# A change to a kernel

A Trainium2 kernel in raw Bass. Each change is traced through the code before it is run; then its result is given, and at the end why.

## The inputs

From the reference program:

~~~python
kernel_name = 'mk_xattn_ffn_d1_seqx_r8_f5f931'
~~~

The reference program's inputs, by name, type and shape:

~~~text
x: float32 [4, 512, 128]
ctx_1024: float32 [4, 77, 128]
L0_xattn_w_q: float32 [128, 128]
L0_xattn_b_q: float32 [128]
L0_xattn_w_kv: float32 [128, 256]
L0_xattn_b_kv: float32 [256]
L0_xattn_w_out: float32 [128, 128]
L0_xattn_b_out: float32 [128]
L0_ffn_gate_w: float32 [8, 128]
L0_ffn_gate_b: float32 [8]
L0_ffn_w1: float32 [8, 128, 176]
L0_ffn_b1: float32 [8, 176]
L0_ffn_w3: float32 [8, 128, 176]
L0_ffn_b3: float32 [8, 176]
L0_ffn_w2: float32 [8, 176, 128]
L0_ffn_b2: float32 [8, 128]
L0_ffn_sw1: float32 [128, 176]
L0_ffn_sb1: float32 [176]
L0_ffn_sw3: float32 [128, 176]
L0_ffn_sb3: float32 [176]
L0_ffn_sw2: float32 [176, 128]
L0_ffn_sb2: float32 [128]
~~~

## The kernel

This version passes the check below. Parts that the changes do not touch are left out, as marked.

~~~python
from contextlib import ExitStack
import concourse.bass as bass
from concourse import mybir
from concourse.alu_op_type import AluOpType as ALU
B, S, D, Z = 4, 512, 128, 77
HEADS, HD = 16, 8
E, HID = 8, 176
P = 128
NT = S // P
HZ = HEADS * Z
NZC = -(-HZ // P)
HZP = NZC * P
HALF = HZ // 2
QUART = HZ // 4
VC = HD + 1
VW_W = HEADS * VC
WIN_HEADS = 11
NFC = -(-(E + 1) * HID // P)
NEC = E * HID // P
FP = NFC * P
BANK = 512
EPS = 1e-5
MASK = 1e12
GW = 96
REP = 3 * Z
CHUNKS = list(range(NEC, NFC)) + list(range(NEC))
assert NEC * P == E * HID
C_ID, C_HM, C_TRI, C_ZM, C_LT = 0, P, P + HEADS, P + HEADS + Z, P + HEADS + Z + NZC * HEADS
C_END = C_LT + E * E
V_BQ, V_BK, V_BV, V_B1, V_B3 = 0, 1, 2, 3, 3 + NFC
V_BO = V_B3 + NFC
V_GB = V_BO + D
V_END = V_GB + E
def build(nc, x, ctx_t, ctx_rep, w_q, w_kv, w_out, gate_wt, w1, w3, w2, b2, vecs, consts, sel_rows, out):
    f32, f32r = mybir.dt.float32, mybir.dt.float32r
    ACT = mybir.ActivationFunctionType
    AX = mybir.AxisListType.X
    st = ExitStack()
    with st:
        def sb(name, cols, dt=f32):
            return st.enter_context(nc.sbuf_tensor(name, [P, cols], dt))
        def bank(name, n=1):
            return st.enter_context(nc.psum_tensor(name, [P, n * BANK], f32))
        def sem(name):
            return st.enter_context(nc.semaphore(name))
# ... lines 46 to 91 left out
        rwt = sb("rwt", S, f32r)
# ... lines 93 to 112 left out
        def tile_of(ap, t):
            return ap[:, t * P:(t + 1) * P]
        def turn_bank(f, g):
            return ps_t if f is not None else (ps_t, ps_u, ps_v)[g]
        def lg_banks(f, half):
            return ps_rby if f is None and half % 2 else ps_lg
        def group(g):
            return range(4 * g, min(4 * g + 4, NZC))
        def routed(n):
            return CHUNKS[n] < NEC
        NSH = NFC - NEC
        def h_slot(n):
            return n % 3 if n else 3
        SPLIT = list(range(3, 8))
        AIDED = [2, 8, 9, 10, 11]
        ALONE = [n for n in range(NFC) if routed(n) and n not in AIDED]
        def before(chunks, n):
            return sum(1 for i in chunks if i < n)
# ... lines 131 to 153 left out
        gate_ready, gchain, gexp_ready, gsub_ready = sem("gate_ready"), sem("gchain"), sem("gexp_ready"), sem("gsub_ready")
        rw_ready, rwt_ps_ready, rwt_ready = (sem(n) for n in ("rw_ready", "rwt_ps_ready", "rwt_ready"))
        u_ready, u_moved = sem("u_ready"), sem("u_moved")
        v_ready, p_ready = sem("v_ready"), sem("p_ready")
        t_ready, rb_ready, pr_ready, h_ready = sem("t_ready"), sem("rb_ready"), sem("pr_ready"), sem("h_ready")
# ... lines 159 to 162 left out
        N_KV_IN, N_ATTN_IN, N_FFN_IN, N_PADS = 3, 3, 10, 12
        def pipeline(engine, first, both, last):
            first()
            with engine.Fori(1, B) as a:
                both(a, a - 1)
            last(B - 1)
        def spread_keys(engine, kb, k, a):
            return engine.tensor_tensor(kb[:, :].rearrange("p (h z) -> p h z", h=HEADS),
                                        k[:, bass.ds(a * Z, Z)].bitcast(f32).unsqueeze(1).broadcast_to([P, HEADS, Z]),
                                        cst[:, C_HM:C_HM + HEADS].unsqueeze(2).broadcast_to([P, HEADS, Z]), ALU.mult)
# ... lines 173 to 196 left out
            def fetch(b):
                sp.wait_ge(vp_ready, 3 * b)
                sp.dma_start(rep_cur[:, :], ctx_rep[:, bass.ds(b * REP, REP)]).then_inc(rep_in, 16)
                sp.wait_ge(ln1_done, b * NT + NT)
                sp.wait_ge(xt_ps_ready, b)
                sp.dma_start(xn1[:, :], x_all[:, bass.ds(b * S, S)]).then_inc(xn1_in, 16)
            def store(b):
                sp.wait_ge(y_moved, b + 2)
                sp.dma_start(out[b, :, :], y_sb[:, :]).then_inc(out_done, 16)
# ... lines 206 to 221 left out
            def rstd_step(out_, in_):
                return pool.tensor_tensor(out_, in_, mhalf[:, 0:in_.shape[1]], ALU.pow)
            def rstd2_step(a):
                pool.wait_ge(ln2_eps, a + 1)
                rstd_step(rstd2[:, :], veps2[:, :]).then_inc(ln2_rstd, 1)
            def keys(a):
                pool.wait_ge(mx_ready, 2 * NT * a + 1)
                spread_keys(pool, kb_hi, k_hi, a).then_inc(kb_ready, 1)
                spread_keys(pool, kb_lo, k_lo, a).then_inc(kb_ready, 1)
            def values(a, g):
                c0, n = group(g)[0], len(group(g))
                pool.wait_ge(v_moved, 3 * a + g + 1)
                pool.tensor_tensor(vw4[:, c0:c0 + n, :, 0:HD],
                                   v_sb[:, c0 * P:(c0 + n) * P].rearrange("p (c h v) -> p c h v", c=n, v=HD),
                                   cst[:, C_ZM + c0 * HEADS:C_ZM + (c0 + n) * HEADS]
                                   .rearrange("p (c h) -> p c h", c=n).unsqueeze(3).broadcast_to([P, n, HEADS, HD]),
                                   ALU.mult).then_inc(vw_ready, 1)
            def weights():
                third = slice(64, 96)
                pool.wait_ge(w_his, 1)
                pool.wait_ge(ln1_rstd, 2)
                pool.tensor_tensor(b2_st[third, :], b2_sb[third, :], b2_st[third, :].bitcast(f32), ALU.subtract).then_inc(w_split, 1)
                pool.wait_ge(w_split, 1)
                for i, (lo, w, hi) in enumerate(((w1_lo, w1_sb, w1_hi), (w3_lo, w3_sb, w3_hi), (w2_lo, w2_sb, w2_hi))):
                    pool.wait_ge(w_his, 2 + i)
                    pool.tensor_tensor(lo[:, :], w[:, :], hi[:, :].bitcast(f32), ALU.subtract).then_inc(w_split, 1)
            def multiply(f, n):
                pool.wait_ge(p_ready, f * NFC + n + 3)
                pool.wait_ge(rb_moved, f * len(AIDED) + before(AIDED, n) + 2)
                pool.wait_ge(h_ready, f * NFC + n - 1)
                pool.tensor_tensor(pr_sb[n % 2][:, :], rb_sb[:, :], p_sb[n % 2][:, :], ALU.mult).then_inc(pr_aided, 1)
            def lower(f, n):
                k = f * NFC + n
                pool.wait_ge(h_hi_ready, f * len(SPLIT) + before(SPLIT, n) + 1)
                pool.wait_ge(down_done, k + 1)
                pool.tensor_tensor(h_lo[n % 3][:, :], h_sb[h_slot(n)][:, :], h_hi[n % 3][:, :].bitcast(f32),
                                   ALU.subtract).then_inc(h_lo_ready, 1)
# ... lines 259 to 277 left out
            def both(a, f):
                keys(a)
                for g in range(3):
                    values(a, g)
                multiply(f, 2)
                for n in SPLIT:
                    lower(f, n)
                multiply(f, 8)
                multiply(f, 9)
                rstd2_step(a)
                multiply(f, 10)
                multiply(f, 11)
            def last(f):
                for n in range(NFC):
                    if n in SPLIT:
                        lower(f, n)
                    if n in AIDED:
                        multiply(f, n)
            pipeline(pool, first, both, last)
        @block.scalar
        def _(act):
# ... lines 299 to 302 left out
            def weights(i):
                if i == 0:
                    act.wait_ge(ffn_in, 16 * N_FFN_IN)
                    act.wait_ge(pads, N_PADS)
                    act.activation(w2_sb[:, NEC * P:FP], w2_sb[:, NEC * P:FP], ACT.Copy, scale=0.5).then_inc(w2_half, 1)
                    act.activation(b2_st[:, :], b2_sb[:, :], ACT.Copy).then_inc(w_his, 1)
                if i == 2:
                    act.wait_ge(w2_half, 1)
                hi, w = ((w1_hi, w1_sb), (w3_hi, w3_sb), (w2_hi, w2_sb), (sel, sel_sb))[i]
                act.activation(hi[:, :], w[:, :], ACT.Copy).then_inc(w_his, 1)
            def normalise_2(a, tiles):
                act.wait_ge(ln2_shift, a)
                for t in tiles:
                    act.activation(tile_of(xn2, t), tile_of(x1, t), ACT.Identity,
                                   bias=nmr2[:, t:t + 1], scale=rstd2[:, t:t + 1]).then_inc(xn2_ready, 1)
            def move_xt(a):
                act.wait_ge(xt_ps_ready, a + 1)
                act.activation(xt[:, :], ps_t[:, :], ACT.Copy).then_inc(xt_ready, 1)
            def q_upper(a):
                act.wait_ge(q_ps_ready, a + 1)
                act.activation(q_hi[:, :], ps_m[:, :], ACT.Identity, bias=bq).then_inc(q_hi_ready, 1)
            def move_values(a, g):
                n = len(group(g)) * P
                act.wait_ge(vp_ready, 3 * a + g + 1)
                act.wait_ge(vw_ready, 3 * a + 1)
                act.activation(v_sb[:, g * BANK:g * BANK + n], (ps_m if g == 1 else ps_t)[:, 0:n], ACT.Copy).then_inc(v_moved, 1)
            def exps(a, half):
                t, g = divmod(half, 2)
                part = lg[t % 2][:, g * HALF:(g + 1) * HALF]
                act.wait_ge(lg_sub, a * 2 * NT + half + 2)
                act.activation(part, part, ACT.Exp).then_inc(exp_done, 1)
            def move_pt(a, t, g, f):
                cols = min(BANK, HZP - g * BANK)
                act.wait_ge(pt_ps_ready, a * 3 * NT + 3 * t + g + 1)
                if t >= 2 and g == 0:
                    act.wait_ge(av_ready, a * NT + t - 1)
                act.activation(pt[t % 2][:, g * BANK:g * BANK + cols], turn_bank(f, g)[:, 0:cols], ACT.Copy).then_inc(pt_moved, 1)
            def move_aot(a):
                act.wait_ge(aot_ps_ready, a + 1)
                act.activation(aot[:, :], ps_t[:, :], ACT.Identity, bias=bv).then_inc(aot_ready, 1)
            def move_x2(a):
                act.wait_ge(x2_ps_ready, a + 1)
                act.activation(x2t[:, :], ps_t[:, :], ACT.Copy).then_inc(x2_ready, 1)
            def x2_upper(f):
                act.wait_ge(x2_ps_ready, f + 1)
                act.wait_ge(v_ready, f * NFC + 1)
                act.activation(x2t_hi[:, :], ps_t[:, :], ACT.Copy).then_inc(x2_hi_ready, 1)
            def router_exp(f):
                act.wait_ge(gsub_ready, f + 1)
                act.activation(ge[:, :], ge[:, :], ACT.Exp).then_inc(gexp_ready, 1)
            def move_rwt(f):
                act.wait_ge(rwt_ps_ready, f + 1)
                act.activation(rwt[:, :], ps_t[:, :], ACT.Copy).then_inc(rwt_ready, 1)
            def u_step(f, n):
                k, c = f * NFC + n, CHUNKS[n]
                act.wait_ge(u_ready, k + 1)
                act.wait_ge(p_ready, k + 1)
                act.activation(u_sb[n % 2][:, :], ps_u[:, :], ACT.Identity, bias=vec[:, V_B1 + c:V_B1 + c + 1]) \
                    .then_inc(u_moved, 1)
            def move_rb(f, n):
                if n not in AIDED:
                    return
                e = f * NEC + n - NSH
                act.wait_ge(rb_ready, e + 1)
                act.wait_ge(pr_aided, f * len(AIDED) + before(AIDED, n) + 1)
                act.activation(rb_sb[:, :], ps_rb[:, :], ACT.Copy).then_inc(rb_moved, 1)
            def tanh_step(f, n):
                act.wait_ge(p_ready, f * NFC + n + 3)
                act.activation(t_sb[n % 2][:, :], p_sb[n % 2][:, :], ACT.Tanh, scale=0.5).then_inc(t_ready, 1)
            def upper(f, n):
                if n not in SPLIT:
                    return
                k = f * NFC + n
                act.wait_ge(h_ready, k + 1)
                act.wait_ge(down_done, k + 1)
                act.activation(h_hi[n % 3][:, :], h_sb[h_slot(n)][:, :], ACT.Copy).then_inc(h_hi_ready, 1)
            def move_y(f):
                act.wait_ge(down_done, f * NFC + NFC + 3)
                act.wait_ge(out_done, 16 * f + 16)
                act.activation(y_sb[:, :], ps_y[:, :], ACT.Copy).then_inc(y_moved, 1)
            def first():
                move_xt(0)
                q_upper(0)
                move_values(0, 0)
                move_values(0, 1)
                exps(0, 0)
                move_values(0, 2)
                exps(0, 1)
                for t in range(NT):
                    for g in range(3):
                        move_pt(0, t, g, None)
                    if t < NT - 1:
                        exps(0, 2 * t + 2)
                        exps(0, 2 * t + 3)
                    weights(t)
                move_aot(0)
                move_x2(0)
                x2_upper(0)
                router_exp(0)
                u_step(0, 0)
                tanh_step(0, 0)
            def both(a, f):
                move_xt(a)
                u_step(f, 1)
                q_upper(a)
                move_values(a, 0)
                tanh_step(f, 1)
                u_step(f, 2)
                move_values(a, 1)
                tanh_step(f, 2)
                u_step(f, 3)
                move_rwt(f)
                exps(a, 0)
                move_values(a, 2)
                move_rb(f, 2)
                tanh_step(f, 3)
                exps(a, 1)
                for t in range(NT):
                    n = 4 + t
                    u_step(f, n)
                    move_pt(a, t, 0, f)
                    move_pt(a, t, 1, f)
                    upper(f, n - 1)
                    if t < NT - 1:
                        exps(a, 2 * t + 2)
                    move_pt(a, t, 2, f)
                    tanh_step(f, n)
                    if t < NT - 1:
                        exps(a, 2 * t + 3)
                u_step(f, 8)
                upper(f, 7)
                move_aot(a)
                tanh_step(f, 8)
                for n in range(9, NFC):
                    u_step(f, n)
                    move_rb(f, n - 1)
                    if n == 11:
                        normalise_2(a, range(0, 2))
                    if n == 12:
                        move_x2(a)
                        x2_upper(a)
                    tanh_step(f, n)
                    if n == 11:
                        normalise_2(a, range(2, NT))
                router_exp(a)
                u_step(a, 0)
                tanh_step(a, 0)
                move_y(f)
            def last(f):
                for n in range(1, NFC):
                    u_step(f, n)
                    upper(f, n - 1)
                    if n > 3:
                        move_rb(f, n - 1)
                    tanh_step(f, n)
                    if n == 3:
                        move_rwt(f)
                        move_rb(f, 2)
                move_y(f)
            pipeline(act, first, both, last)
        @block.vector
        def _(dve):
            for s, credit in ((lg_sub, 1), (mx_ready, 1), (vw_ready, 1), (p_ready, 2), (pr_ready, 1), (down_done, 3), (rb_moved, 1), (pr_aided, 1)):
                dve.sem_inc(s, credit)
            def stats1_step(tiles):
                for t in tiles:
                    dve.bn_stats(stats1[:, 6 * t:6 * t + 6], tile_of(x_all, t)).then_inc(ln1_stats, 1)
            def ln1(tiles):
                for t in tiles:
                    dve.wait_ge(ln1_stats, t + 1)
                    dve.bn_aggr(mv1[:, 2 * t:2 * t + 2], stats1[:, 6 * t:6 * t + 6]).then_inc(ln1_mv, 1)
                t0, t1 = tiles[0], tiles[-1] + 1
                dve.wait_ge(ln1_mv, t1)
                dve.tensor_scalar(veps1[:, t0:t1], mv1[:, 2 * t0:2 * t1].rearrange("p (t s) -> p t s", s=2)[:, :, 1], EPS, None,
                                  ALU.add).then_inc(ln1_eps, 1)
            def normalise1(part, tiles):
                dve.wait_ge(ln1_rstd, part + 1)
                if part == 1:
                    dve.wait_ge(xb_ready, 1)
                for t in tiles:
                    dve.tensor_scalar(tile_of(xn1 if part == 0 else x_all, t), tile_of(x_all, t), mv1[:, 2 * t:2 * t + 1],
                                      rstd1[:, t:t + 1], ALU.subtract, ALU.mult).then_inc(ln1_done, 1)
            def q_lower(a):
                dve.wait_ge(q_hi_ready, a + 1)
                dve.scalar_tensor_tensor(q_lo[:, :], ps_m[:, :], bq, q_hi[:, :].bitcast(f32),
                                         ALU.add, ALU.subtract).then_inc(q_lo_ready, 1)
            def logits(a, half, f):
                t, g = divmod(half, 2)
                k = a * 2 * NT + half
                dst = lg[t % 2][:, g * HALF:(g + 1) * HALF].rearrange("p (a h z) -> p a h z", a=2, z=Z)
                m = mx[:, g * 8:g * 8 + 8].rearrange("p (a h) -> p a h", a=2)
                src = lg_banks(f, half)[:, :].rearrange("p (a n) -> p a n", a=2)[:, :, 0:QUART].rearrange("p a (h z) -> p a h z", z=Z)
                dve.wait_ge(lg_ready, k + 1)
                if half >= 4:
                    dve.wait_ge(pt_ps_ready, a * 3 * NT + 3 * (t - 1))
                if t == 0:
                    dve.tensor_tensor(dst, src, cst[:, C_TRI:C_TRI + Z].unsqueeze(1).unsqueeze(1).broadcast_to([P, 2, 4, Z]),
                                      ALU.subtract).then_inc(lg_masked, 1)
                    src = dst
                    dve.wait_ge(lg_masked, 2 * a + g + 1)
                dve.tensor_reduce(m, src, AX, ALU.max).then_inc(mx_ready, 1)
                dve.wait_ge(mx_ready, k + 2)
                dve.tensor_tensor(dst, src, m.unsqueeze(3).broadcast_to([P, 2, 4, Z]), ALU.subtract).then_inc(lg_sub, 1)
            def normalise(a, pr):
                src = ps_m[:, 0:2 * VW_W].rearrange("p (t h v) -> p t h v", t=2, v=VC)
                rd = rden[:, :].rearrange("p (t h) -> p t h", t=2)
                dve.wait_ge(av_ready, a * NT + 2 * pr + 2)
                dve.reciprocal(rd, src[:, :, :, HD]).then_inc(rden_ready, 1)
                dve.wait_ge(rden_ready, 2 * a + pr + 1)
                dve.tensor_tensor(ao[:, 2 * pr * P:2 * (pr + 1) * P].rearrange("p (t h v) -> p t h v", t=2, v=HD),
                                  src[:, :, :, 0:HD], rd.unsqueeze(3).broadcast_to([P, 2, HEADS, HD]),
                                  ALU.mult).then_inc(ao_ready, 1)
            def residual(a):
                dve.wait_ge(proj_ready, a + 1)
                dve.wait_ge(xb_ready, 1)
                dve.tensor_tensor(x1[:, :], ps_m[:, :], xb_all[:, bass.ds(a * S, S)], ALU.add).then_inc(x1_ready, 1)
            def stats2_step(a):
                dve.wait_ge(x1_ready, a + 1)
                for t in range(NT):
                    dve.bn_stats(stats2[:, 6 * t:6 * t + 6], tile_of(x1, t)).then_inc(ln2_stats, 1)
            def ln2(a):
                dve.wait_ge(ln2_stats, a * NT + NT)
                dve.memset(spare[:, :], 0.0)
                for t in range(NT):
                    dve.bn_aggr(mv2[:, 2 * t:2 * t + 2], stats2[:, 6 * t:6 * t + 6]).then_inc(ln2_mv, 1)
                dve.wait_ge(ln2_mv, a * NT + NT)
                dve.tensor_scalar(veps2[:, :], mv2[:, :].rearrange("p (t s) -> p t s", s=2)[:, :, 1], EPS, None,
                                  ALU.add).then_inc(ln2_eps, 1)
            def normalise2(a):
                dve.wait_ge(ln2_rstd, a + 1)
                for t in range(NT):
                    dve.tensor_scalar(tile_of(xn2, t), tile_of(x1, t), mv2[:, 2 * t:2 * t + 1], rstd2[:, t:t + 1],
                                      ALU.subtract, ALU.mult).then_inc(xn2_ready, 1)
            def shift2(a):
                dve.wait_ge(ln2_rstd, a + 1)
                dve.scalar_tensor_tensor(nmr2[:, :], mv2[:, :].rearrange("p (t s) -> p t s", s=2)[:, :, 0], -1.0,
                                         rstd2[:, :], ALU.mult, ALU.mult).then_inc(ln2_shift, 1)
            def x2_lower(f):
                dve.wait_ge(x2_hi_ready, f + 1)
                dve.tensor_tensor(x2t_lo[:, :], ps_t[:, :], x2t_hi[:, :].bitcast(f32), ALU.subtract).then_inc(x2_lo_ready, 1)
            LINKS = 12
            def link(f, i, ins):
                ins.then_inc(gchain, 1)
                dve.wait_ge(gchain, f * LINKS + i)
            def per_token(ap):
                return ap[:, :].unsqueeze(2).broadcast_to([P, NT, E])
            def tok(ap):
                return ap[:, :].rearrange("p (t e) -> p t e", t=NT)
            def router_scores(f):
                scores = ps_m[:, 0:NT * GW].rearrange("p (t n) -> p t n", t=NT)[:, :, 0:E]
                dve.wait_ge(gate_ready, f + 1)
                link(f, 1, dve.tensor_reduce(gmax[:, :], scores, AX, ALU.max))
                dve.tensor_tensor(tok(ge), scores, per_token(gmax), ALU.subtract).then_inc(gsub_ready, 1)
            def router_softmax(f):
                dve.wait_ge(gexp_ready, f + 1)
                link(f, 2, dve.tensor_reduce(gsum[:, :], tok(ge), AX, ALU.add))
                link(f, 3, dve.reciprocal(grec[:, :], gsum[:, :]))
                link(f, 4, dve.tensor_tensor(tok(gs), tok(ge), per_token(grec), ALU.mult))
                link(f, 5, dve.tensor_tensor(tok(gbias), tok(gs),
                                             vec[:, V_GB:V_GB + E].unsqueeze(1).broadcast_to([P, NT, E]), ALU.add))
            def router_compare(f):
                mine = tok(gbias).unsqueeze(3).broadcast_to([P, NT, E, E])
                others = tok(gbias).unsqueeze(2).broadcast_to([P, NT, E, E])
                dve.tensor_tensor(cgt[:, :].rearrange("p (t e f) -> p t e f", e=E, f=E), others, mine, ALU.is_gt)
                last = dve.tensor_tensor(ceq[:, :].rearrange("p (t e f) -> p t e f", e=E, f=E), others, mine, ALU.is_equal)
                last.then_inc(gchain, 1)
            def router_choose(f):
                dve.wait_ge(gchain, f * LINKS + 6)
                eqt = ceq[:, :].rearrange("p (t n) -> p t n", t=NT)
                link(f, 7, dve.tensor_tensor(eqt, eqt, cst[:, C_LT:C_LT + E * E].unsqueeze(1).broadcast_to([P, NT, E * E]), ALU.mult))
                link(f, 8, dve.tensor_tensor(cgt[:, :], cgt[:, :], ceq[:, :], ALU.add))
                link(f, 9, dve.tensor_reduce(rank[:, :], cgt[:, :].rearrange("p (n f) -> p n f", f=E), AX, ALU.add))
                link(f, 10, dve.tensor_scalar(chosen[:, :], rank[:, :], 2.0, None, ALU.is_lt))
                link(f, 11, dve.tensor_tensor(tok(gs), tok(gs), tok(chosen), ALU.mult))
                link(f, 12, dve.tensor_copy(rw_hi[:, :], gs[:, :]))
                hi = tok(rw_hi).bitcast(f32)
                dve.tensor_copy(rw3[:, :, 0:E], hi)
                dve.tensor_copy(rw3[:, :, 64:64 + E], hi)
                dve.tensor_tensor(rw3[:, :, 32:32 + E], tok(gs), hi, ALU.subtract).then_inc(rw_ready, 1)
            def p_step(f, n):
                k, c = f * NFC + n, CHUNKS[n]
                dve.wait_ge(v_ready, k + 2)
                dve.wait_ge(u_moved, k + 2)
                if n >= 2:
                    dve.wait_ge(t_ready, k - 1)
                    if not routed(n - 2):
                        dve.wait_ge(h_ready, k - 1)
                dve.scalar_tensor_tensor(p_sb[n % 2][:, :], ps_v[:, :], vec[:, V_B3 + c:V_B3 + c + 1],
                                         u_sb[n % 2][:, :], ALU.add, ALU.mult).then_inc(p_ready, 1)
            def multiply(f, n):
                if n in ALONE:
                    k, e = f * NFC + n, f * NEC + n - NSH
                    dve.wait_ge(h_ready, k - 1)
                    dve.wait_ge(p_ready, k + 3)
                    dve.wait_ge(rb_ready, e + 1)
                    dve.tensor_tensor(pr_sb[n % 2][:, :], ps_rb[:, :], p_sb[n % 2][:, :], ALU.mult).then_inc(pr_ready, 1)
            def gate(f, n):
                k, src = f * NFC + n, p_sb[n % 2]
                if n in ALONE:
                    dve.wait_ge(pr_ready, f * len(ALONE) + before(ALONE, n) + 2)
                if n in AIDED:
                    dve.wait_ge(pr_aided, f * len(AIDED) + before(AIDED, n) + 2)
                if routed(n):
                    src = pr_sb[n % 2]
                dve.wait_ge(t_ready, k + 1)
                dve.wait_ge(down_done, k + 1)
                dve.scalar_tensor_tensor(h_sb[h_slot(n)][:, :], t_sb[n % 2][:, :], 1.0, src[:, :],
                                         ALU.add, ALU.mult).then_inc(h_ready, 1)
            def first():
                dve.wait_ge(x0_in, 16)
                stats1_step(range(0, NT))
                ln1(range(0, NT))
                normalise1(0, range(0, NT))
                dve.wait_ge(k_bias, 1)
                dve.tensor_copy(k_hi[:, :], k_f[:, :]).then_inc(k_split, 1)
                dve.wait_ge(k_split, 1)
                dve.tensor_tensor(k_lo[:, :], k_f[:, :], k_hi[:, :].bitcast(f32), ALU.subtract).then_inc(k_split, 1)
                dve.wait_ge(attn_in, 16 * N_ATTN_IN)
                dve.wait_ge(k_split, 2)
                spread_keys(dve, kb_lo, k_lo, 0).then_inc(kb_lo_ready, 1)
                dve.tensor_copy(vw4[:, :, :, HD], cst[:, C_ZM:C_ZM + NZC * HEADS].rearrange("p (c h) -> p c h", c=NZC)) \
                    .then_inc(ones_ready, 1)
                q_lower(0)
                logits(0, 0, None)
                logits(0, 1, None)
                for t in range(NT):
                    if t < NT - 1:
                        logits(0, 2 * t + 2, None)
                    if t == 2:
                        normalise(0, 0)
                    if t < NT - 1:
                        logits(0, 2 * t + 3, None)
                    if t == 0:
                        dve.wait_ge(x_in, 16)
                        stats1_step(range(NT, 2 * NT))
                    if t == 1:
                        stats1_step(range(2 * NT, B * NT))
                        ln1(range(NT, B * NT))
                normalise(0, 1)
                residual(0)
                stats2_step(0)
                ln2(0)
                normalise1(1, range(NT, 2 * NT))
                normalise2(0)
                x2_lower(0)
                router_scores(0)
                p_step(0, 0)
                normalise1(1, range(2 * NT, B * NT))
            def both(a, f):
                router_softmax(f)
                gate(f, 0)
                p_step(f, 1)
                router_compare(f)
                q_lower(a)
                router_choose(f)
                p_step(f, 2)
                logits(a, 0, f)
                gate(f, 1)
                p_step(f, 3)
                logits(a, 1, f)
                gate(f, 2)
                for t in range(NT):
                    n = 4 + t
                    if t == 2:
                        normalise(a, 0)
                    multiply(f, n - 1)
                    gate(f, n - 1)
                    if t < NT - 1:
                        logits(a, 2 * t + 2, f)
                    p_step(f, n)
                    if t < NT - 1:
                        logits(a, 2 * t + 3, f)
                normalise(a, 1)
                multiply(f, 7)
                gate(f, 7)
                p_step(f, 8)
                p_step(f, 9)
                gate(f, 8)
                residual(a)
                stats2_step(a)
                ln2(a)
                p_step(f, 10)
                gate(f, 9)
                shift2(a)
                p_step(f, 11)
                gate(f, 10)
                p_step(f, 12)
                gate(f, 11)
                x2_lower(a)
                multiply(f, 12)
                gate(f, 12)
                router_scores(a)
                p_step(a, 0)
            def last(f):
                gate(f, 0)
                p_step(f, 1)
                router_softmax(f)
                router_compare(f)
                p_step(f, 2)
                router_choose(f)
                gate(f, 1)
                p_step(f, 3)
                gate(f, 2)
                for n in range(4, NFC):
                    if n - 1 in ALONE:
                        multiply(f, n - 1)
                        gate(f, n - 1)
                    p_step(f, n)
                    if n - 1 in AIDED:
                        gate(f, n - 1)
                multiply(f, NFC - 1)
                gate(f, NFC - 1)
            pipeline(dve, first, both, last)
        @block.tensor
        def _(pe):
            pe.sem_inc(v_ready, 1)
            def three(dst, hi, lo, mhi, mlo, start=True, stop=True):
                pe.matmul(dst, hi, mhi, start=start, stop=False)
                pe.matmul(dst, hi, mlo, start=False, stop=False)
                return pe.matmul(dst, lo, mhi, start=False, stop=stop)
            def transposes(src):
                for t in range(NT):
                    last = pe.transpose(tile_of(ps_t, t), tile_of(src, t), ident)
                return last
            pe.wait_ge(kv_in, 16 * N_KV_IN)
            pe.matmul(ps_t[:, 0:B * Z], wkv_sb[:, 0:D], ctx_sb[:, :], start=True, stop=True).then_inc(k_proj, 1)
            pe.wait_ge(k_bias, 1)
            def turn_x(a):
                if type(a) is int:
                    pe.wait_ge(attn_in, 16 * N_ATTN_IN)
                    pe.wait_ge(ln1_done, NT)
                else:
                    pe.wait_ge(xn1_in, 16 * a)
                transposes(xn1).then_inc(xt_ps_ready, 1)
            def queries(a, f):
                pe.wait_ge(xt_ready, a + 1)
                if f is not None:
                    pe.wait_ge(gsub_ready, f + 1)
                pe.matmul(ps_m[:, :], wq_sb[:, :], xt[:, :], start=True, stop=True).then_inc(q_ps_ready, 1)
            def values(a, g, f):
                if g == 0:
                    if type(a) is not int:
                        pe.wait_ge(rep_in, 16 * a)
                    pe.wait_ge(xt_ready, a + 1)
                elif g == 1:
                    pe.wait_ge(q_hi_ready, a + 1)
                    pe.wait_ge(q_lo_ready, a + 1)
                elif f is not None:
                    pe.wait_ge(rwt_ready, f + 1)
                else:
                    pe.wait_ge(v_moved, 3 * a + 1)
                dst = ps_m if g == 1 else ps_t
                for c in group(g):
                    o = c * P % Z
                    last = pe.matmul(tile_of(dst, c - 4 * g), rep_cur[:, o:o + P], wkv_sb[:, D:2 * D], start=True, stop=True)
                last.then_inc(vp_ready, 1)
            def logits(a, half, f):
                t, g = divmod(half, 2)
                k = a * 2 * NT + half
                if half == 0:
                    if f is None:
                        pe.wait_ge(kb_ready, 1)
                        pe.wait_ge(kb_lo_ready, 1)
                    else:
                        pe.wait_ge(kb_ready, 2 * a + 1)
                    pe.wait_ge(q_hi_ready, a + 1)
                    pe.wait_ge(q_lo_ready, a + 1)
                if f is not None:
                    pe.wait_ge(lg_sub, k + 1)
                elif half >= 2:
                    pe.wait_ge(lg_sub, k)
                for i in range(2):
                    cols = slice(g * HALF + i * QUART, g * HALF + (i + 1) * QUART)
                    last = three(lg_banks(f, half)[:, i * BANK:i * BANK + QUART], tile_of(q_hi, t), tile_of(q_lo, t), kb_hi[:, cols], kb_lo[:, cols])
                last.then_inc(lg_ready, 1)
            def turn_probs(a, t, g, f):
                k = a * 3 * NT + 3 * t + g
                if g == 0:
                    pe.wait_ge(exp_done, a * 2 * NT + 2 * t + 2)
                    if t == 0:
                        pe.wait_ge(v_moved, 3 * a + 3)
                if f is not None:
                    pe.wait_ge(pt_moved, k + 1)
                elif t > 0:
                    pe.wait_ge(pt_moved, k - 1)
                for c in group(g):
                    last = pe.transpose(tile_of(turn_bank(f, g), c - 4 * g), tile_of(lg[t % 2], c), ident)
                last.then_inc(pt_ps_ready, 1)
            def weigh(a, t):
                pe.wait_ge(pt_moved, a * 3 * NT + 3 * t + 4)
                if t == 0:
                    pe.wait_ge(vw_ready, 3 * a + 4)
                    pe.wait_ge(ones_ready, 1)
                if t == 2:
                    pe.wait_ge(ao_ready, 2 * a + 1)
                o = (t % 2) * VW_W
                for c in range(NZC):
                    w0 = 0 if c == 0 else min(c * P // Z, HEADS - WIN_HEADS) * VC
                    w1_ = VW_W if c == 0 else w0 + WIN_HEADS * VC
                    last = pe.matmul(ps_m[:, o + w0:o + w1_], tile_of(pt[t % 2], c),
                                     vw[:, c * VW_W + w0:c * VW_W + w1_], start=(c == 0), stop=(c == NZC - 1))
                last.then_inc(av_ready, 1)
            def turn_ao(a):
                pe.wait_ge(ao_ready, 2 * a + 2)
                transposes(ao).then_inc(aot_ps_ready, 1)
            def project(a):
                pe.wait_ge(aot_ready, a + 1)
                pe.wait_ge(wo_in, 16)
                for t in range(NT):
                    last = pe.matmul(tile_of(ps_m, t), tile_of(aot, t), wo_sb[:, :], start=True, stop=True)
                last.then_inc(proj_ready, 1)
            def turn_x2(a):
                pe.wait_ge(xn2_ready, a * NT + NT)
                transposes(xn2).then_inc(x2_ps_ready, 1)
            def router(a):
                pe.wait_ge(x2_ready, a + 1)
                pe.wait_ge(ffn_in, 16 * N_FFN_IN)
                for t in range(NT):
                    last = pe.matmul(ps_m[:, t * GW:(t + 1) * GW], tile_of(x2t, t), gw_sb[:, :], start=True, stop=True)
                last.then_inc(gate_ready, 1)
            def up_u(f, n):
                k, c = f * NFC + n, CHUNKS[n]
                pe.wait_ge(u_moved, k + 1)
                three(ps_u[:, :], tile_of(w1_hi, c), tile_of(w1_lo, c), x2t_hi[:, :], x2t_lo[:, :]).then_inc(u_ready, 1)
            def up_v(f, n):
                k, c = f * NFC + n, CHUNKS[n]
                pe.wait_ge(p_ready, k + 2)
                three(ps_v[:, :], tile_of(w3_hi, c), tile_of(w3_lo, c), x2t_hi[:, :], x2t_lo[:, :]).then_inc(v_ready, 1)
            def spread(f, n):
                if n - 1 in AIDED:
                    pe.wait_ge(rb_moved, f * len(AIDED) + before(AIDED, n - 1) + 2)
                else:
                    pe.wait_ge(pr_ready, f * len(ALONE) + before(ALONE, n) + 1)
                pe.matmul(ps_rb[:, :], tile_of(sel, CHUNKS[n]), rwt[:, :], start=True, stop=True).then_inc(rb_ready, 1)
            def down(f, n, start=False, stop=False):
                c = CHUNKS[n]
                if start:
                    pe.wait_ge(y_moved, f + 1)
                if n in SPLIT:
                    pe.wait_ge(h_lo_ready, f * len(SPLIT) + before(SPLIT, n) + 1)
                else:
                    pe.wait_ge(h_ready, f * NFC + n + 1)
                    return pe.matmul(ps_y[:, :], tile_of(w2_sb, c), h_sb[h_slot(n)][:, :], start=start, stop=stop).then_inc(down_done, 1)
                return three(ps_y[:, :], tile_of(w2_hi, c), tile_of(w2_lo, c), h_hi[n % 3][:, :], h_lo[n % 3][:, :],
                             start=start, stop=stop).then_inc(down_done, 1)
            def bias_and_residual(f):
                pe.wait_ge(rwt_ready, f + 1)
                pe.matmul(ps_y[:, :], b2_st[:, :], rwt[:, :], start=False, stop=False)
                for t in range(NT):
                    pe.matmul(tile_of(ps_y, t), tile_of(x1, t), ident, start=False, stop=False)
            def turn_rw(a, f):
                pe.wait_ge(rw_ready, f + 1)
                if a is not None:
                    pe.wait_ge(v_moved, 3 * a + 1)
                transposes(rw).then_inc(rwt_ps_ready, 1)
            def first():
                turn_x(0)
                queries(0, None)
                logits(0, 0, None)
                logits(0, 1, None)
                for g in range(3):
                    values(0, g, None)
                for t in range(NT):
                    if t < NT - 1:
                        logits(0, 2 * t + 2, None)
                        logits(0, 2 * t + 3, None)
                    for g in range(3):
                        turn_probs(0, t, g, None)
                    weigh(0, t)
                turn_ao(0)
                project(0)
                turn_x2(0)
                start_up(0)
            def start_up(a):
                router(a)
                pe.wait_ge(w_split, 4)
                pe.wait_ge(x2_hi_ready, a + 1)
                pe.wait_ge(x2_lo_ready, a + 1)
                up_u(a, 0)
                up_v(a, 0)
            def both(a, f):
                turn_x(a)
                up_u(f, 1)
                up_v(f, 1)
                queries(a, f)
                values(a, 0, f)
                up_u(f, 2)
                up_v(f, 2)
                values(a, 1, f)
                logits(a, 0, f)
                up_u(f, 3)
                turn_rw(a, f)
                up_v(f, 3)
                down(f, 0, start=True)
                bias_and_residual(f)
                spread(f, 2)
                values(a, 2, f)
                logits(a, 1, f)
                up_u(f, 4)
                spread(f, 3)
                up_v(f, 4)
                turn_probs(a, 0, 0, f)
                logits(a, 2, f)
                turn_probs(a, 0, 1, f)
                down(f, 1)
                turn_probs(a, 0, 2, f)
                logits(a, 3, f)
                weigh(a, 0)
                for t in range(1, NT - 1):
                    n = 4 + t
                    up_u(f, n)
                    spread(f, n - 1)
                    turn_probs(a, t, 0, f)
                    logits(a, 2 * t + 2, f)
                    turn_probs(a, t, 1, f)
                    down(f, n - 3)
                    up_v(f, n)
                    turn_probs(a, t, 2, f)
                    logits(a, 2 * t + 3, f)
                    weigh(a, t)
                up_u(f, 7)
                spread(f, 6)
                turn_probs(a, NT - 1, 0, f)
                up_v(f, 7)
                turn_probs(a, NT - 1, 1, f)
                down(f, 4)
                turn_probs(a, NT - 1, 2, f)
                weigh(a, NT - 1)
                for n in range(8, NFC):
                    up_u(f, n)
                    spread(f, n - 1)
                    down(f, n - 3)
                    up_v(f, n)
                    if n == 8:
                        turn_ao(a)
                    if n == 9:
                        project(a)
                    if n == 12:
                        turn_x2(a)
                down(f, 10)
                spread(f, 12)
                start_up(a)
                down(f, 11)
                down(f, 12, stop=True)
            def last(f):
                for n in range(1, NFC):
                    up_u(f, n)
                    if n >= 4:
                        spread(f, n - 1)
                    if n >= 5:
                        down(f, n - 3)
                    up_v(f, n)
                    if n == 2:
                        down(f, 0, start=True)
                    if n == 3:
                        down(f, 1)
                        turn_rw(None, f)
                        bias_and_residual(f)
                        spread(f, 2)
                spread(f, 12)
                down(f, 10)
                down(f, 11)
                down(f, 12, stop=True)
            pipeline(pe, first, both, last)
def kernel(**inputs):
    import numpy as np
    import concourse.bacc as bacc
    from concourse.bass_utils import run_bass_kernel_spmd
    a = {k: np.asarray(v) for k, v in inputs.items()}
    f = np.float32
    def rows(v, n):
        flat = np.concatenate([v.reshape(-1), np.zeros(n * P - v.size, f)])
        return flat.reshape(n, P).T
    x = a["x"].reshape(B, NT, P, D).transpose(0, 2, 1, 3).reshape(B, P, NT * D)
    ctx = a["ctx_1024"].transpose(2, 0, 1)
    ctx_t = ctx.reshape(D, B * Z)
    ctx_rep = np.concatenate([ctx, ctx, ctx], axis=2).reshape(D, B * REP)
    def up(w, sw):
        return np.concatenate([w.transpose(1, 0, 2).reshape(D, E * HID), sw], axis=1)
    w2 = np.concatenate([a["L0_ffn_w2"].reshape(E * HID, D), a["L0_ffn_sw2"], np.zeros((FP - (E + 1) * HID, D), f)])
    w2 = w2.reshape(NFC, P, D).transpose(1, 0, 2).reshape(P, FP)
    b1 = np.concatenate([a["L0_ffn_b1"].reshape(-1), a["L0_ffn_sb1"]])
    b3 = np.concatenate([a["L0_ffn_b3"].reshape(-1), a["L0_ffn_sb3"]])
    vecs = np.concatenate([
        a["L0_xattn_b_q"][:, None], a["L0_xattn_b_kv"][:D, None], a["L0_xattn_b_kv"][D:, None], rows(b1, NFC), rows(b3, NFC),
        np.broadcast_to(a["L0_xattn_b_out"], (P, D)), np.broadcast_to(a["L0_ffn_gate_b"], (P, E)),
    ], axis=1)
    zrow = np.arange(HZP).reshape(NZC, P).T // Z
    consts = np.concatenate([
        np.eye(P, dtype=f),
        (np.arange(P)[:, None] // HD == np.arange(HEADS)).astype(f),
        np.where(np.arange(Z)[None, :] >= np.arange(P)[:, None], f(MASK), f(0)),
        (zrow[:, :, None] == np.arange(HEADS)).astype(f).reshape(P, NZC * HEADS),
        np.broadcast_to(np.tril(np.ones((E, E), f), -1).reshape(-1), (P, E * E)),
    ], axis=1)
    sel_rows = np.where(np.arange(NEC * P)[None, :] // HID == np.arange(E)[:, None], f(0.5), f(0))
    arrays = {
        "x": x, "ctx_t": ctx_t, "ctx_rep": ctx_rep, "w_q": a["L0_xattn_w_q"], "w_kv": a["L0_xattn_w_kv"],
        "w_out": a["L0_xattn_w_out"], "gate_wt": a["L0_ffn_gate_w"].T,
        "w1": up(a["L0_ffn_w1"], a["L0_ffn_sw1"]), "w3": up(a["L0_ffn_w3"], a["L0_ffn_sw3"]), "w2": w2,
        "b2": np.concatenate([a["L0_ffn_b2"], a["L0_ffn_sb2"][None]]), "vecs": vecs, "consts": consts, "sel_rows": sel_rows,
    }
    arrays = {k: np.ascontiguousarray(v) for k, v in arrays.items()}
    nc = bacc.Bacc("TRN2", target_bir_lowering=False, num_devices=1)
    args = [nc.dram_tensor(k, v.shape, mybir.dt.from_np(v.dtype), kind="ExternalInput").ap() for k, v in arrays.items()]
    out = nc.dram_tensor("out", (B, D, S), mybir.dt.float32, kind="ExternalOutput").ap()
# ... lines 1009 to 1012 left out
~~~

## The check

Each version is built for the chip and then run in the instruction-level simulator with its race detector on. The run must end, and the outputs must be finite and agree with the reference within bounds. A version can fail by a data race, a semaphore race, a deadlock, NaN or inf, wrong values, a read of memory that it has not written, or a refusal by the build. The simulator fills memory that was never written with NaN and refuses most reads of bytes that still belong to an earlier tile.

## Change 1, to the kernel above

~~~diff
--- before.py
+++ after.py
@@ -388,18 +388,20 @@
                 exps(0, 0)
                 move_values(0, 2)
                 exps(0, 1)
+                exps(0, 2)
+                exps(0, 3)
                 for t in range(NT):
                     for g in range(3):
                         move_pt(0, t, g, None)
-                    if t < NT - 1:
-                        exps(0, 2 * t + 2)
-                        exps(0, 2 * t + 3)
+                    if t < NT - 2:
+                        exps(0, 2 * t + 4)
+                        exps(0, 2 * t + 5)
                     weights(t)
                 move_aot(0)
                 move_x2(0)
                 x2_upper(0)
+                u_step(0, 0)
                 router_exp(0)
-                u_step(0, 0)
                 tanh_step(0, 0)
             def both(a, f):
                 move_xt(a)
@@ -444,8 +446,8 @@
                     tanh_step(f, n)
                     if n == 11:
                         normalise_2(a, range(2, NT))
+                u_step(a, 0)
                 router_exp(a)
-                u_step(a, 0)
                 tanh_step(a, 0)
                 move_y(f)
             def last(f):
@@ -625,13 +627,14 @@
                 q_lower(0)
                 logits(0, 0, None)
                 logits(0, 1, None)
-                for t in range(NT):
-                    if t < NT - 1:
-                        logits(0, 2 * t + 2, None)
-                    if t == 2:
+                logits(0, 2, None)
+                logits(0, 3, None)
+                for t in range(NT):
+                    if t < NT - 2:
+                        logits(0, 2 * t + 4, None)
+                        logits(0, 2 * t + 5, None)
+                    if t == 1:
                         normalise(0, 0)
-                    if t < NT - 1:
-                        logits(0, 2 * t + 3, None)
                     if t == 0:
                         dve.wait_ge(x_in, 16)
                         stats1_step(range(NT, 2 * NT))
@@ -677,18 +680,18 @@
                 gate(f, 7)
                 p_step(f, 8)
                 p_step(f, 9)
-                gate(f, 8)
                 residual(a)
                 stats2_step(a)
+                gate(f, 8)
+                p_step(f, 10)
                 ln2(a)
-                p_step(f, 10)
                 gate(f, 9)
                 shift2(a)
                 p_step(f, 11)
                 gate(f, 10)
                 p_step(f, 12)
+                x2_lower(a)
                 gate(f, 11)
-                x2_lower(a)
                 multiply(f, 12)
                 gate(f, 12)
                 router_scores(a)
@@ -697,10 +700,10 @@
                 gate(f, 0)
                 p_step(f, 1)
                 router_softmax(f)
+                p_step(f, 2)
                 router_compare(f)
-                p_step(f, 2)
+                gate(f, 1)
                 router_choose(f)
-                gate(f, 1)
                 p_step(f, 3)
                 gate(f, 2)
                 for n in range(4, NFC):
@@ -862,12 +865,14 @@
                 logits(0, 1, None)
                 for g in range(3):
                     values(0, g, None)
-                for t in range(NT):
-                    if t < NT - 1:
-                        logits(0, 2 * t + 2, None)
-                        logits(0, 2 * t + 3, None)
+                logits(0, 2, None)
+                logits(0, 3, None)
+                for t in range(NT):
                     for g in range(3):
                         turn_probs(0, t, g, None)
+                    if t < NT - 2:
+                        logits(0, 2 * t + 4, None)
+                        logits(0, 2 * t + 5, None)
                     weigh(0, t)
                 turn_ao(0)
                 project(0)
@@ -894,17 +899,18 @@
                 turn_rw(a, f)
                 up_v(f, 3)
                 down(f, 0, start=True)
+                logits(a, 1, f)
+                spread(f, 2)
                 bias_and_residual(f)
-                spread(f, 2)
                 values(a, 2, f)
-                logits(a, 1, f)
                 up_u(f, 4)
                 spread(f, 3)
                 up_v(f, 4)
+                down(f, 1)
                 turn_probs(a, 0, 0, f)
                 logits(a, 2, f)
                 turn_probs(a, 0, 1, f)
-                down(f, 1)
+                down(f, 2)
                 turn_probs(a, 0, 2, f)
                 logits(a, 3, f)
                 weigh(a, 0)
@@ -915,7 +921,7 @@
                     turn_probs(a, t, 0, f)
                     logits(a, 2 * t + 2, f)
                     turn_probs(a, t, 1, f)
-                    down(f, n - 3)
+                    down(f, n - 2)
                     up_v(f, n)
                     turn_probs(a, t, 2, f)
                     logits(a, 2 * t + 3, f)
@@ -925,13 +931,16 @@
                 turn_probs(a, NT - 1, 0, f)
                 up_v(f, 7)
                 turn_probs(a, NT - 1, 1, f)
-                down(f, 4)
+                down(f, 5)
                 turn_probs(a, NT - 1, 2, f)
+                up_u(f, 8)
                 weigh(a, NT - 1)
                 for n in range(8, NFC):
-                    up_u(f, n)
+                    if n > 8:
+                        up_u(f, n)
                     spread(f, n - 1)
-                    down(f, n - 3)
+                    if n > 8:
+                        down(f, n - 3)
                     up_v(f, n)
                     if n == 8:
                         turn_ao(a)
~~~

### Trace

1. The hunks in order.
   - ACT `first`: `exps(0, 2)` and `exps(0, 3)` are hoisted before the loop, and later exps run one tile ahead (lg[0], lg[1], lg_sub, exp_done). `u_step(0, 0)` moves before `router_exp(0)` (u_sb[0], ps_u, u_moved, ge).
   - ACT `both`: `u_step(a, 0)` moves before `router_exp(a)`.
   - DVE `first`: logits 2 and 3 are hoisted, 4 to 7 run one tile early, and `normalise(0, 0)` moves to t == 1 (lg, mx, ps_lg, ps_rby, ps_m, rden, ao).
   - DVE `both`: `gate(f, 8)` moves after `stats2_step`, `p_step(f, 10)` before `ln2`, and `x2_lower(a)` before `gate(f, 11)`.
   - DVE `last`: `p_step(f, 2)` moves before `router_compare`, and `gate(f, 1)` before `router_choose`.
   - PE `first`: logits 2 and 3 come before the loop; logits 4 to 7 come after each tile's transposes.
   - PE `both`, head: `logits(a, 1)` and then `spread(f, 2)` move ahead of `bias_and_residual(f)`. `down(f, 1)` and `down(f, 2)` come earlier (ps_lg, ps_rb, rwt, ps_y).
   - PE `both`, tile loop and tail: each down is one chunk earlier (`n - 2`, then 5), `up_u(f, 8)` comes before `weigh(a, NT - 1)`, and n == 8 has neither up_u nor down.

2. PE `first`, logits. For f None, `elif half >= 2: pe.wait_ge(lg_sub, k)` with lg_sub credited 1. Half 2 needs 2, so half 0 is subtracted and ps_lg is free. Half 3 needs half 1 for ps_rby. Half 5 needs 5, so half 3 is done. DVE for half 4 waits `pt_ps_ready` >= 3, and PE has all three `turn_probs(0, 0, g)` before `logits(0, 4)`; those have no pt_moved wait at t == 0. Half 6 waits for 6, met by the t == 1 transposes, which also precede it. Reuse of lg[0] and lg[1] is ordered, with no cycle.

3. ACT `first`. `exps(0, 2)` needs lg_sub 4, met by DVE half 2. `exps(0, 4)` needs lg_sub 6 and stands after the three `move_pt(0, 0, g)`. PE has issued the transposes and logits 4 without waiting for those moves. PE `weigh(0, 0)` then waits pt_moved 4. This closes.

4. Does `normalise(0, 0)` before `ln1(range(NT, B * NT))` stall Pool? It waits av_ready 2, hence vw_ready 4. In the earlier order DVE logits 4 and 5 preceded that ln1, and PE issued them after `weigh(0, 0)`, which already waits `vw_ready` >= 4. So Pool's values could not have depended on the second ln1_eps. The new order also places ACT `weights(0)` (pads 12, ffn_in) on the path through `move_pt(0, 1, g)`. Who increments pads is in lines left out, so that part is not settled here.

5. Does `u_step(a, 0)` before `router_exp(a)` overwrite u_sb[0] under `p_step(f, 12)`? Its own wait `p_ready` >= k + 1, with credit 2, covers only through p(f, 11). But `tanh_step(f, 12)` stands earlier on ACT and waits `p_ready, f * NFC + n + 3` = 13f + 15, that is 13f + 13 products, so p(f, 12) has completed. The overwrite is ordered. PE's `up_u(a, 0)` depends on x2_hi and x2_lo, not on gexp_ready, so there is no cycle.

6. DVE `both`. `residual(a)` needs project at PE n == 9. Ahead of it are up_u 9 (u8 moved), spread 8 (product 7), down 6 (h_lo of 6) and up_v 9 (p8). None needs gate 8. `p_step(f, 10)` needs t_ready for chunk 8, up_v 10 and u10. u10 waits for p8 only, and up_v 10 waits for p9. `x2_lower(a)` needs ACT `x2_upper`, which follows rb11. rb11 needs spread 11, which waits on rb10, and Pool's `multiply(f, 10)`. Pool needs p10 and gate 8, both earlier on DVE. Closed.

7. Downs in PE `both`. The order is 0, 1, 2, then 3 (n = 5), 4 (n = 6), 5, then 6 to 9 at n = 9 to 12, then 10, 11, 12. Each occurs once, in order. Down 3 needs `upper(f, 3)`, which ACT does at t = 0 after pt(0,1). Down 4 needs upper 4, at t = 1. Down 5 needs upper 5, at t = 2. Each stands before the ACT move of the tile where PE waits. Down 2 needs gate 2, which DVE reaches before logits 2; gate 2 needs Pool's product 2, which needs spread 2, already issued. `up_u(f, 8)` needs u7, ACT's first step of t = 3. Nothing here closes a cycle.

8. PE `both`, head, for a = 1, f = 0. The issue order is now `up_u(f, 3)`, `turn_rw(a, f)`, `up_v(f, 3)`, `down(f, 0)`, `logits(a, 1)`, `spread(f, 2)`, `bias_and_residual(f)`. Spread 2 runs `pe.matmul(ps_rb[:, :], tile_of(sel, CHUNKS[n]), rwt[:, :], ...)`. The writer of rwt is ACT `move_rwt`: `act.activation(rwt[:, :], ps_t[:, :], ACT.Copy).then_inc(rwt_ready, 1)`. What orders that write before this read?

9. The wait inside spread for n = 2: n - 1 = 1 is not AIDED, so it is `pr_ready` >= 0 + 0 + 1. The credit alone meets that at f = 0. The rwt_ready >= f + 1 waits are in `bias_and_residual` and `values(a, 2, f)`, and both now come after spread 2. Before the change bias_and_residual came first and covered it.

10. Could an earlier PE wait carry the order indirectly? `up_v(f, 3)` waits p_ready 5, that is p0 to p2, and p2 needs ACT only through u2. ACT runs u3 and then move_rwt, both after u2. `down(f, 0)` waits for gate 0 (tanh 0) and y_moved from the previous round. `logits(a, 1)` waits lg_sub for half 0; on DVE that follows choose, p2 and logits 0, none of which waits for anything ACT does after move_rwt. The first such signal is exp_done, waited for in `turn_probs(a, 0, 0)`, which is later. `turn_rw` itself only fills ps_t and increments rwt_ps_ready. So no chain from rwt_ready reaches spread 2.

11. The Trainium skill says that engines are independent and synchronise only through semaphores, so ACT's write and PE's read of rwt are unordered. It repeats in every trip. At f = 0 rwt has not held this batch's weights before; at f >= 1 a late copy would leave the previous batch's weights. On likely timing the ACT copy lands during up_v 3 and DVE's logits 0, so the values may well be correct while the ordering is missing.

12. The remaining move, `logits(a, 1)` ahead of `values(a, 2)`, uses ps_lg guarded by lg_sub k + 1, and closes. In DVE `last`, p2 needs u2, v2 and gate 0; gate 1 needs tanh 1. PE `last` keeps bias_and_residual before spread 2, so that path stays ordered.

13. The forecast weighs one fault that the printed waits leave open on every schedule: PE reads rwt in `spread(f, 2)` with no order after `move_rwt(f)`. The left-out pads lines are a smaller doubt. The race detector should report the rwt pair first, as a data race in the first trip of the pipelined loop.

Verdict before the run: it fails with a data race (chance of passing: 4 in 100).

### Result

The version failed with a data race.

~~~text
RaceCondition: Single-core race (core 0)
READ(rwt) without proper synchronization with prior op WRITE(rwt) which is Activation instruction #48, but this READ is only synchronized with Activation instructions through #44.
Prior Instruction I-449 : ACT Activation wait:S[rwt_ps_ready]>=R[Activation_Activation_pipeline_fori_400_i_snap_403] out=[dt.float32r@rwt_set:[[512, 128], [1, 512]]] in=[dt.float32@ps_t_set:[[512, 128], [1, 512]], 0, 1, 0] func=ActivationFunctionType.Copy  update:S[rwt_ready]++1
Current Instruction I-1845 :  PE Matmult wait:S[pr_ready]>=R[PE_tmp_1842] out=[dt.float32@ps_rby_set:[[1024, 128], [1, 512]]] in=[dt.float32r@rwt_set:[[512, 128], [1, 512]], dt.float32r@sel_set:[[1408, 128], [1, 128]]] start_tensor_calc=True stop_tensor_calc=True tile_size=(128, 128) tile_position=(0, 0)  update:S[rb_ready]++1
~~~

## Trying a fix

Steps 8 to 10 found this fault. I-449, Activation #48, is `move_rwt`; I-1845 is the Matmult of `spread(f, 2)`, waiting only on `pr_ready` and synchronised only through #44. The repair supplies `rwt_ready` there and keeps the new order; `last` is already covered.

~~~diff
--- before.py
+++ after.py
@@ -901,4 +901,5 @@
                 down(f, 0, start=True)
                 logits(a, 1, f)
+                pe.wait_ge(rwt_ready, f + 1)
                 spread(f, 2)
                 bias_and_residual(f)
~~~

`rwt_ready` >= f + 1 requires the copy for batch f before the first read of `rwt`. ACT reaches `move_rwt(f)` without needing `spread(f, 2)`, since `turn_rw`, `values(a, 1, f)` and `up_v(f, 3)` stand earlier on PE, so no cycle appears. No count changes. The remaining doubt is a hidden second fault in the other moves, especially around the left-out `pads` and Pool lines in the prologue. Chance of passing: 86 in 100.

The patched version passed the check.

The run confirms that ordering `spread(f, 2)` after `move_rwt(f)` was all that the check still asked for, and that the `pads` doubt does not show there; the patched version was not run on a chip. The patch cures the fault. It gives up only a start of `spread(f, 2)` before the copy completes, which was the race itself; the changed issue order stays. No other printed place needs mending.

## Why change 1 failed

The deciding rule is in the Trainium skill's architecture page: engines run in parallel and synchronise only through semaphores. Before the change, `bias_and_residual(f)` stood first, and its `pe.wait_ge(rwt_ready, f + 1)` protected the spread through PE's own order. The increment is attached to the copy, so waiting for it is a real cure. A chip can be harmed too, reading old or partly copied routing weights.

The trace in hindsight. Steps 8 to 10 decided it, with the right cause.

Step 10 has two false phrases. "p2 needs ACT only through u2": `p_step(f, 2)` also waits `t_ready` >= k - 1, so it needs tanh 0, which is earlier on ACT. "The first such signal is exp_done": PE first meets `rwt_ready` in `bias_and_residual(f)`, then `rb_moved` in `spread(f, 3)`, both before `turn_probs(a, 0, 0, f)`. The conclusion stands.

Step 6, "u10 waits for p8 only", is false: `u_step` also waits `u_ready`.

Step 4's doubt about `pads` rested on left-out lines; the patched version keeps those moves and passed, which settles it for the simulator. Step 11's timing was a guess, not run.

To carry over. When an instruction is moved ahead of another on the same engine, check whether what it passes held the only wait for an operand that it uses, and evaluate the moved instruction's own waits with their credits at the first trip.
